# A change to a kernel

A Trainium2 kernel in Tile for eight cores. Each change is traced through the code before it is run; then its result is given, and at the end why.

## The inputs

From the reference program:

~~~python
kernel_name = 'mk_sandwich_d1_jaxref_r8_28a12d'
~~~

The reference program's inputs, by name, type and shape, before any split over the cores:

~~~text
L0_attn_x: bfloat16 [8, 512, 128]
L0_attn_ln_g: bfloat16 [128]
L0_attn_ln_b: bfloat16 [128]
L0_attn_W_in: bfloat16 [128, 512]
L0_attn_conv_w: bfloat16 [256, 1, 4]
L0_attn_conv_b: bfloat16 [256]
L0_attn_W_xp: bfloat16 [256, 40]
L0_attn_W_dt: bfloat16 [8, 256]
L0_attn_dt_bias: bfloat16 [256]
L0_attn_A_log: bfloat16 [256, 16]
L0_attn_D_skip: bfloat16 [256]
L0_attn_W_out: bfloat16 [256, 128]
L0_ffn_W_router: bfloat16 [128, 8]
L0_ffn_b_router: bfloat16 [8]
L0_ffn_W1: bfloat16 [8, 128, 512]
L0_ffn_b1: bfloat16 [8, 512]
L0_ffn_W2: bfloat16 [8, 512, 128]
L0_ffn_b2: bfloat16 [8, 128]
~~~

## The kernel

This version passes the check below. Lines that stand in the diff are not repeated here, as marked.

~~~python
# ... lines 1 to 20 stand in the diff
        tc.sbuf_pool(name="ch", bufs=2) as cp,
# ... lines 22 to 35 stand in the diff
        nc.scalar.dma_start(out=win[:], in_=ins["L0_attn_W_in"][:, :])
        cwr = wp.tile([128, 1024], BF, name="cwr")
        nc.sync.dma_start(
# ... lines 39 to 100 stand in the diff
            S.activation(out_ap, l[:], ACT.Exp, scale=-0.5)
        st = fp.tile([128, NCH, 6], F32, name="st")
# ... lines 103 to 299 stand in the diff
            ri = cp.tile([128, 1], F32, name="ri")
            V.reciprocal(ri[:], sm[:])
# ... lines 302 to 329 stand in the diff
            (recv,) = cc.sems
            cc.remote_dma_broadcast_einops(every[:], mine, remote_sem=recv, repeat="R p f -> S p R f")
            cc.wait_inc(recv, 16, acquire=[every[:]])
        nc.sync.dma_start(
            out=out.rearrange("b (c p) d -> p b c d", p=128),
            in_=every[:].rearrange("p b (c d) -> p b c d", d=128),
        )
~~~

## The check

Each version is built for the chip and then run in the instruction-level simulator with its race detector on. The run must end, and the outputs must be finite and agree with the reference within bounds. A version can fail by a data race, a semaphore race, a deadlock, NaN or inf, wrong values, a read of memory that it has not written, or a refusal by the build. The simulator fills memory that was never written with NaN and refuses most reads of bytes that still belong to an earlier tile. Tile gives a tile its slot at its first write; tiles of one tag take their slots in the order in which the code first writes them, while other ready work may be reordered; a deadlock over slots is found when the kernel is built. The race detector takes semaphore waits and drains, with what follows from them, as order. Queue order serves between TensorE's matmuls and transposes, except in the row-tile case below; on another engine it does not order a compute instruction's write after an earlier compute instruction's read, whatever the distance. It also counts as data races, when nothing orders them, two engines on one PSUM bank and 32-partition quadrant, reads included; two matmuls from different row tiles of one tiling mode into one bank and quadrant; and two Pool instructions in which different Q7 cores both read or both write the same 16 partitions, the cores being counted from each operand's start partition. A wait on an engine's compute instruction covers its earlier compute instructions. Most reads of SBUF or PSUM bytes last written under another tensor's name are refused, padding included.

## Change 1, to the kernel above

~~~diff
--- before.py
+++ after.py
@@ -1,20 +1,22 @@
 import concourse.bass as bass
 from concourse import mybir
-from concourse.kernels.custom_comms.mesh import tile_mesh_allgather_device
 dt = mybir.dt
 F32, F32R, BF, FH = dt.float32, dt.float32r, dt.bfloat16, dt.float16
 ACT = mybir.ActivationFunctionType
 OP = mybir.AluOpType
+ET = mybir.EngineType
 BIG = 1e20
 EPS = 1e-5
 NCH = 4
 T = 128
+LNEXP = "natural_log_exp_and_others"
 def input_shard_spec():
     return {"L0_attn_x": (("core_a", "core_b", "hbm"), None, None)}
 def kernel(tc, ins, outs):
     nc = tc.nc
     out = outs[0]
     x = ins["L0_attn_x"]
+    V, S, G, PE = nc.vector, nc.scalar, nc.gpsimd, nc.tensor
     with (
         tc.sbuf_pool(name="w", bufs=1) as wp,
         tc.sbuf_pool(name="f", bufs=1) as fp,
@@ -22,14 +24,10 @@
         tc.sbuf_pool(name="sc", bufs=3) as sp,
         tc.psum_pool(name="ps", bufs=1) as pp,
         tc.tile_pool(name="dr", bufs=1, space=bass.MemoryType.DRAM) as dp,
+        tc.manual_schedule(engines={ET.PE, ET.Activation, ET.DVE, ET.Pool}),
     ):
-        V, S, G, PE = nc.vector, nc.scalar, nc.gpsimd, nc.tensor
-        def big(name="mm"):
-            return pp.tile([128, 512], F32, name=name, tag="a", bufs=2)
-        def bigB(name="mmb"):
-            return pp.tile([128, 512], F32, name=name, tag="b", bufs=2)
-        def misc(shape, dtype=F32, name="ms"):
-            return pp.tile(shape, dtype, name=name, tag="m", bufs=2)
+        def bank(tag, shape=(128, 512), dtype=F32, bufs=1):
+            return pp.tile(list(shape), dtype, name="ps_" + tag, tag=tag, bufs=bufs)
         x_sb = fp.tile([128, NCH, 128], BF, name="x_sb")
         nc.sync.dma_start(out=x_sb[:], in_=x[0].rearrange("(c p) d -> p c d", p=128))
         win = wp.tile([128, 512], BF, name="win")
@@ -39,62 +37,68 @@
             out=cwr[:],
             in_=ins["L0_attn_conv_w"].rearrange("d o k -> o (d k)").broadcast_to([128, 1024]),
         )
-        rows = wp.tile([8, 128], BF, name="rows")
-        nc.scalar.dma_start(out=rows[0:2, :], in_=ins["L0_attn_conv_b"].rearrange("(h p) -> h p", p=128))
-        nc.scalar.dma_start(out=rows[2:4, :], in_=ins["L0_attn_dt_bias"].rearrange("(h p) -> h p", p=128))
+        rows = wp.tile([6, 128], BF, name="rows")
         nc.scalar.dma_start(out=rows[4:6, :], in_=ins["L0_attn_D_skip"].rearrange("(h p) -> h p", p=128))
-        nc.scalar.dma_start(out=rows[6:7, :], in_=ins["L0_attn_ln_g"].rearrange("(h p) -> h p", p=128))
-        nc.scalar.dma_start(out=rows[7:8, :], in_=ins["L0_attn_ln_b"].rearrange("(h p) -> h p", p=128))
+        nc.sync.dma_start(out=rows[2:3, :], in_=ins["L0_attn_ln_g"].rearrange("(h p) -> h p", p=128))
+        nc.sync.dma_start(out=rows[3:4, :], in_=ins["L0_attn_ln_b"].rearrange("(h p) -> h p", p=128))
+        nc.sync.dma_start(out=rows[0:2, :], in_=ins["L0_attn_conv_b"].rearrange("(h p) -> h p", p=128))
         wxp = wp.tile([128, 2, 40], BF, name="wxp")
         nc.sync.dma_start(out=wxp[:], in_=ins["L0_attn_W_xp"].rearrange("(h p) n -> p h n", p=128))
         wdt = wp.tile([8, 256], BF, name="wdt")
         nc.sync.dma_start(out=wdt[:], in_=ins["L0_attn_W_dt"][:, :])
+        dtrow = wp.tile([1, 256], BF, name="dtrow")
+        nc.sync.dma_start(out=dtrow[:], in_=ins["L0_attn_dt_bias"].rearrange("(o d) -> o d", o=1))
         alog = wp.tile([128, 2, 16], BF, name="alog")
         nc.sync.dma_start(out=alog[:], in_=ins["L0_attn_A_log"].rearrange("(h p) n -> p h n", p=128))
         wout = wp.tile([128, 2, 128], BF, name="wout")
-        nc.sync.dma_start(out=wout[:], in_=ins["L0_attn_W_out"].rearrange("(h p) n -> p h n", p=128))
+        nc.scalar.dma_start(out=wout[:], in_=ins["L0_attn_W_out"].rearrange("(h p) n -> p h n", p=128))
         w1 = wp.tile([128, 8, 512], BF, name="w1")
-        nc.sync.dma_start(out=w1[:], in_=ins["L0_ffn_W1"].rearrange("e i f -> i e f"))
         w1l = wp.tile([128, 8, 512], BF, name="w1l")
-        nc.sync.dma_start(
-            out=w1l[:],
-            in_=ins["L0_ffn_W1"][:, 127:128, :].rearrange("e i f -> i e f").broadcast_to([128, 8, 512]),
-        )
+        wr = wp.tile([128, 8], BF, name="wr")
+        wrl = wp.tile([128, 8], BF, name="wrl")
+        brt = wp.tile([1, 8], BF, name="brt")
         w2 = wp.tile([128, 32, 128], BF, name="w2")
-        nc.sync.dma_start(out=w2[:], in_=ins["L0_ffn_W2"].rearrange("e (f p) d -> p (e f) d", p=128))
         b2 = wp.tile([1, 1024], BF, name="b2")
-        nc.sync.dma_start(out=b2[:], in_=ins["L0_ffn_b2"].rearrange("(o e) d -> o (e d)", o=1))
-        wr = wp.tile([128, 8], BF, name="wr")
-        nc.sync.dma_start(out=wr[:], in_=ins["L0_ffn_W_router"][:, :])
-        wrl = wp.tile([128, 8], BF, name="wrl")
-        nc.sync.dma_start(out=wrl[:], in_=ins["L0_ffn_W_router"][127:128, :].broadcast_to([128, 8]))
-        brt = wp.tile([1, 8], BF, name="brt")
-        nc.sync.dma_start(out=brt[:], in_=ins["L0_ffn_b_router"].rearrange("(o e) -> o e", o=1))
-        dtrow = wp.tile([1, 256], BF, name="dtrow")
-        nc.scalar.dma_start(out=dtrow[:], in_=ins["L0_attn_dt_bias"].rearrange("(o d) -> o d", o=1))
+        def load_ffn():
+            nc.sync.dma_start(out=w1[:], in_=ins["L0_ffn_W1"].rearrange("e i f -> i e f"))
+            nc.sync.dma_start(
+                out=w1l[:],
+                in_=ins["L0_ffn_W1"][:, 127:128, :].rearrange("e i f -> i e f").broadcast_to([128, 8, 512]),
+            )
+            nc.sync.dma_start(out=wr[:], in_=ins["L0_ffn_W_router"][:, :])
+            nc.sync.dma_start(out=wrl[:], in_=ins["L0_ffn_W_router"][127:128, :].broadcast_to([128, 8]))
+            nc.sync.dma_start(out=brt[:], in_=ins["L0_ffn_b_router"].rearrange("(o e) -> o e", o=1))
+            nc.sync.dma_start(out=w2[:], in_=ins["L0_ffn_W2"].rearrange("e (f p) d -> p (e f) d", p=128))
+            nc.sync.dma_start(out=b2[:], in_=ins["L0_ffn_b2"].rearrange("(o e) d -> o (e d)", o=1))
         def sel(out_ap, in_ap, n):
             G.affine_select(
                 out=out_ap, in_=in_ap,
                 pattern=[[0, n], [-1, 128]] if n > 1 else [[-1, 128]],
                 compare_op=OP.is_equal, fill=0.0, base=0, channel_multiplier=1,
             )
+        wz0 = wp.tile([128, 512], BF, name="wz0")
+        V.memset(wz0[:], 0.0)
+        xnT = fp.tile([128, 3 + 512], F32R, name="xnT")
+        V.memset(xnT[:, 0:3].bitcast(F32), 0.0)
+        wxr = wp.tile([128, 2, 128], F32R, name="wxr")
+        V.memset(wxr[:].bitcast(F32), 0.0)
+        epsc = wp.tile([128, 2], F32, name="epsc")
+        V.memset(epsc[:, 0:1], EPS)
+        V.memset(epsc[:, 1:2], EPS * EPS)
+        onesr = wp.tile([1, 128], F32R, name="onesr")
+        V.memset(onesr[:].bitcast(F32), 1.0)
+        onesb = wp.tile([1, 128], BF, name="onesb")
+        V.memset(onesb[:], 1.0)
         onesf = wp.tile([128, 128], F32, name="onesf")
         G.memset(onesf[:], 1.0)
         ident = wp.tile([128, 128], F32, name="ident")
         sel(ident[:], onesf[:], 1)
         identb = wp.tile([128, 128], BF, name="identb")
         G.tensor_copy(identb[:], ident[:])
-        id16 = wp.tile([128, 128], FH, name="id16")
-        G.tensor_scalar(id16[:], ident[:], 16.0, None, op0=OP.mult)
-        onesb = wp.tile([1, 128], BF, name="onesb")
-        G.memset(onesb[:], 1.0)
-        onesr = wp.tile([1, 512], F32R, name="onesr")
-        G.memset(onesr[:].bitcast(F32), 1.0)
-        dtr = wp.tile([1, 256], F32R, name="dtr")
-        G.tensor_copy(dtr[:], dtrow[:])
-        epsc = wp.tile([128, 2], F32, name="epsc")
-        G.memset(epsc[:, 0:1], EPS)
-        G.memset(epsc[:, 1:2], EPS * EPS)
+        pw = bank("h")
+        for i in range(9):
+            PE.matmul(pw[:], lhsT=wz0[:, 0:128], rhs=wz0[:], start=True, stop=True)
+        S.preload_act_table_set(LNEXP)
         def rstd(out_ap, var_ap, w, scale=1.0, b=0):
             l = cp.tile([128, w], F32, name="lnv", tag=f"lnv{w}")
             S.activation(l[:], var_ap, ACT.Ln, bias=epsc[:, b:b + 1], scale=scale)
@@ -103,197 +107,265 @@
         mv = fp.tile([128, NCH, 2], F32, name="mv")
         for c in range(NCH):
             V.bn_stats(st[:, c, :], x_sb[:, c, :])
+        for c in range(NCH):
             V.bn_aggr(mv[:, c, :], st[:, c, :])
         rr = fp.tile([128, NCH], F32, name="rr")
         r1 = fp.tile([128, NCH], F32, name="r1")
         rstd(rr[:], mv[:, :, 1], NCH, scale=1.0 + EPS, b=1)
-        rstd(r1[:], mv[:, :, 1], NCH)
-        xh = fp.tile([128, NCH, 128], F32, name="xh")
-        psx = big("psx")
-        for c in range(NCH):
-            V.tensor_scalar(xh[:, c, :], x_sb[:, c, :], mv[:, c, 0:1], rr[:, c:c + 1], op0=OP.subtract, op1=OP.mult)
-            PE.transpose(psx[:, c * 128:(c + 1) * 128], xh[:, c, :], ident[:])
-        xn0 = fp.tile([128, NCH, 128], BF, name="xn0")
-        for c in range(NCH):
-            G.tensor_scalar(xn0[:, c, :], x_sb[:, c, :], mv[:, c, 0:1], r1[:, c:c + 1], op0=OP.subtract, op1=OP.mult)
-        psv = misc([128, 8], BF, "psv")
-        PE.transpose(psv[:], rows[:], identb[0:8, 0:8])
-        vec = wp.tile([128, 8], F32, name="vec")
-        V.tensor_copy(vec[:], psv[:])
-        convb, dtb, dsk, lng, lnb = vec[:, 0:2], vec[:, 2:4], vec[:, 4:6], vec[:, 6:7], vec[:, 7:8]
         wf = wp.tile([128, 4, 256], F32R, name="wf")
         cwv = cwr[:].rearrange("p (d k) -> p k d", k=4)
         for k in range(4):
             G.tensor_tensor(wf[:, k, :], win[:, 0:256], cwv[:, k, :], op=OP.mult)
         wz = wp.tile([128, 256], F32R, name="wz")
-        G.tensor_copy(wz[:], win[:, 256:512])
-        wxr = wp.tile([128, 2, 128], F32R, name="wxr")
-        G.memset(wxr[:].bitcast(F32), 0.0)
-        G.tensor_copy(wxr[:, :, 0:16], wxp[:, :, 24:40])
-        G.tensor_copy(wxr[:, :, 16:32], wxp[:, :, 8:24])
-        wo = wp.tile([128, 2, 128], F32R, name="wo")
-        G.tensor_copy(wo[:], wout[:])
+        V.tensor_copy(wz[:], win[:, 256:512])
+        xh = fp.tile([128, NCH, 128], F32, name="xh")
+        psx = bank("a", bufs=2)
+        for c in range(NCH):
+            V.tensor_scalar(xh[:, c, :], x_sb[:, c, :], mv[:, c, 0:1], rr[:, c:c + 1], op0=OP.subtract, op1=OP.mult)
+        psv = bank("m", [128, 6], BF)
+        PE.transpose(psv[:], rows[:], identb[0:6, 0:6])
+        vec = wp.tile([128, 6], F32, name="vec")
+        V.tensor_copy(vec[:], psv[:])
+        convb, lng, lnb, dsk = vec[:, 0:2], vec[:, 2:3], vec[:, 3:4], vec[:, 4:6]
+        for c in range(NCH):
+            PE.transpose(psx[:, c * 128:(c + 1) * 128], xh[:, c, :], ident[:])
+        V.tensor_scalar(xnT[:, 3:515], psx[:], lng, lnb, op0=OP.mult, op1=OP.add)
+        rstd(r1[:], mv[:, :, 1], NCH)
+        ea = wp.tile([128, 2, 16], F32, name="ea")
+        S.activation(ea[:], alog[:], ACT.Exp)
+        S.preload_act_table_set("silu_and_others")
+        sz = fp.tile([128, 2, 512], F32, name="sz")
+        xc = fp.tile([128, 2, 512], F32R, name="xc")
+        for h in range(2):
+            ps = bank("b", bufs=2)
+            PE.matmul(ps[:], lhsT=wz[:, h * 128:(h + 1) * 128], rhs=xnT[:, 3:515], start=True, stop=True)
+            S.activation(sz[:, h, :], ps[:], ACT.Silu)
+            ps = bank("a", bufs=2)
+            for k in range(4):
+                PE.matmul(ps[:], lhsT=wf[:, k, h * 128:(h + 1) * 128], rhs=xnT[:, k:k + 512], start=(k == 0), stop=(k == 3))
+            S.activation(xc[:, h, :], ps[:], ACT.Silu, bias=convb[:, h:h + 1])
         wxt = wp.tile([8, 256], BF, name="wxt")
-        pst = misc([8, 256], BF, "pst")
+        pst = bank("m", [8, 256], BF)
         for h in range(2):
             PE.transpose(pst[:, h * 128:(h + 1) * 128], wxp[:, h, 0:8], identb[:])
         V.tensor_copy(wxt[:], pst[:])
         wc = wp.tile([128, 2, 256], F32R, name="wc")
-        psc = big("psc")
+        psc = bank("y")
         for h in range(2):
             PE.matmul(psc[:, h * 256:(h + 1) * 256], lhsT=wxt[:, h * 128:(h + 1) * 128], rhs=wdt[:], start=True, stop=True)
         V.tensor_copy(wc[:].rearrange("p h d -> p (h d)"), psc[:])
-        ea = wp.tile([128, 2, 16], F32, name="ea")
-        S.activation(ea[:], alog[:], ACT.Exp)
+        dtr = wp.tile([1, 256], F32R, name="dtr")
+        V.tensor_copy(dtr[:], dtrow[:])
+        V.tensor_copy(wxr[:, :, 0:16], wxp[:, :, 24:40])
+        V.tensor_copy(wxr[:, :, 16:32], wxp[:, :, 8:24])
+        S.preload_act_table_set(LNEXP)
+        id16 = wp.tile([128, 128], FH, name="id16")
+        G.tensor_scalar(id16[:], ident[:], 16.0, None, op0=OP.mult)
         dA = wp.tile([128, 2, 16, 128], BF, name="dA")
-        for h in range(2):
-            sel(dA[:, h], ea[:, h, :].unsqueeze(2).broadcast_to([128, 16, 128]), 16)
+        def dA_piece(h, g):
+            sel(dA[:, h, g * 4:g * 4 + 4], ea[:, h, g * 4:g * 4 + 4].unsqueeze(2).broadcast_to([128, 4, 128]), 4)
+        dA_piece(0, 0)
+        dA_piece(0, 1)
+        dA_piece(0, 2)
         dD = wp.tile([128, 2, 128], F32R, name="dD")
-        for h in range(2):
-            sel(dD[:, h, :], dsk[:, h:h + 1].broadcast_to([128, 128]), 1)
-        xnT = fp.tile([128, 3 + 512], F32R, name="xnT")
-        G.memset(xnT[:, 0:3].bitcast(F32), 0.0)
-        V.tensor_scalar(xnT[:, 3:515], psx[:], lng, lnb, op0=OP.mult, op1=OP.add)
-        xc = fp.tile([128, 2, 512], F32R, name="xc")
-        for h in range(2):
-            ps = big("pscv")
-            for k in range(4):
-                PE.matmul(ps[:], lhsT=wf[:, k, h * 128:(h + 1) * 128], rhs=xnT[:, k:k + 512], start=(k == 0), stop=(k == 3))
-            S.activation(xc[:, h, :], ps[:], ACT.Silu, bias=convb[:, h:h + 1])
-        sz = fp.tile([128, 2, 512], F32, name="sz")
-        for h in range(2):
-            ps = bigB("psz")
-            PE.matmul(ps[:], lhsT=wz[:, h * 128:(h + 1) * 128], rhs=xnT[:, 3:515], start=True, stop=True)
-            S.activation(sz[:, h, :], ps[:], ACT.Silu)
+        wo = wp.tile([128, 2, 128], F32R, name="wo")
         delta = fp.tile([128, 2, 512], F32, name="delta")
         du = fp.tile([128, 2, 512], F32, name="du")
         dbf = fp.tile([128, 2, 512], BF, name="dbf")
-        for h in range(2):
-            ps = big("psd")
-            for k in range(2):
-                PE.matmul(ps[:], lhsT=wc[:, k, h * 128:(h + 1) * 128], rhs=xc[:, k, :], start=(k == 0), stop=False)
-            PE.matmul(ps[:], lhsT=dtr[0:1, h * 128:(h + 1) * 128], rhs=onesr[:], start=False, stop=True)
-            m = sp.tile([128, 512], F32, name="spm")
+        a0 = fp.tile([128, NCH, 2, 16], F32, name="a0")
+        duT = [None] * NCH
+        pst8 = {}
+        def tsl(c):
+            return slice(c * T, (c + 1) * T)
+        def pre_a(c, tag):
+            ps = bank(tag, [128, 2, T])
+            for h in range(2):
+                for k in range(2):
+                    PE.matmul(ps[:, h, :], lhsT=wc[:, k, h * 128:(h + 1) * 128], rhs=xc[:, k, tsl(c)], start=(k == 0), stop=False)
+                PE.matmul(ps[:, h, :], lhsT=dtr[0:1, h * 128:(h + 1) * 128], rhs=onesr[:], start=False, stop=True)
+            m = cp.tile([128, 2, T], F32, name="spm")
             S.activation(m[:], ps[:], ACT.Abs)
-            e = sp.tile([128, 512], F32, name="spe")
+            e = cp.tile([128, 2, T], F32, name="spe")
             S.activation(e[:], m[:], ACT.Exp, scale=-1.0)
-            l = sp.tile([128, 512], F32, name="spl")
+            l = cp.tile([128, 2, T], F32, name="spl")
             S.activation(l[:], e[:], ACT.Ln, bias=1.0)
-            w = sp.tile([128, 512], F32, name="spw")
-            V.tensor_scalar(w[:], e[:], 1.0, -1.0, op0=OP.add, op1=OP.add)
-            V.tensor_tensor(w[:], e[:], w[:], op=OP.subtract)
-            V.tensor_tensor(l[:], l[:], w[:], op=OP.add)
-            V.scalar_tensor_tensor(delta[:, h, :], ps[:], 0.0, l[:], op0=OP.max, op1=OP.add)
-            V.tensor_tensor(du[:, h, :], delta[:, h, :], xc[:, h, :].bitcast(F32), op=OP.mult)
-            V.tensor_copy(dbf[:, h, :], delta[:, h, :])
-        psC = bigB("psC")
+            pst8[c] = (ps, e, l)
+        def pre_b(c):
+            ps, e, l = pst8[c]
+            lo = cp.tile([128, 2, T], F32, name="splo")
+            V.tensor_scalar(lo[:], e[:], -0.5, 1.0, op0=OP.mult, op1=OP.add)
+            V.tensor_tensor(lo[:], lo[:], e[:], op=OP.mult)
+            V.tensor_tensor(l[:], l[:], e[:], op=OP.min)
+            V.tensor_tensor(l[:], l[:], lo[:], op=OP.max)
+            V.scalar_tensor_tensor(delta[:, :, tsl(c)], ps[:], 0.0, l[:], op0=OP.max, op1=OP.add)
+        def pre_c(c):
+            S.activation(dbf[:, :, tsl(c)], delta[:, :, tsl(c)], ACT.Copy)
+            V.tensor_tensor(du[:, :, tsl(c)], delta[:, :, tsl(c)], xc[:, :, tsl(c)].bitcast(F32), op=OP.mult)
+            if c > 0:
+                V.tensor_tensor(
+                    a0[:, c], ea[:], delta[:, :, c * T:c * T + 1].broadcast_to([128, 2, 16]), op=OP.mult)
+                S.activation(a0[:, c], a0[:, c], ACT.Exp, scale=-1.0)
+            V.memset(dbf[:, :, c * T:c * T + 1], BIG)
+        def pre_d(c, tag):
+            ps = bank(tag, [128, 2, 128])
+            for h in range(2):
+                PE.transpose(ps[:, h, :], du[:, h, tsl(c)], ident[:])
+            t = fp.tile([128, 2, 128], F32R, name=f"duT{c}")
+            S.activation(t[:], ps[:], ACT.Copy)
+            duT[c] = t
+        pre_a(0, "h")
+        psC = bank("b", bufs=2)
         for k in range(2):
             PE.matmul(psC[:], lhsT=wxr[:, k, :], rhs=xc[:, k, :], start=(k == 0), stop=(k == 1))
         ct = fp.tile([16, 512], FH, name="ct")
         S.activation(ct[:], psC[0:16, :], ACT.Copy, scale=1.0 / 16)
         cd = dp.tile([NCH, 16, T], FH, name="cd")
         nc.sync.dma_start(out=cd[:].rearrange("c n t -> n c t"), in_=ct[:].rearrange("n (c t) -> n c t", c=NCH))
-        psBT = misc([128, NCH, 16], F32, "psBT")
+        psBT = bank("e", [128, NCH, 16])
         for c in range(NCH):
             for k in range(2):
-                PE.matmul(psBT[:, c, :], lhsT=xc[:, k, c * T:(c + 1) * T], rhs=wxr[:, k, 16:32], start=(k == 0), stop=(k == 1))
+                PE.matmul(psBT[:, c, :], lhsT=xc[:, k, tsl(c)], rhs=wxr[:, k, 16:32], start=(k == 0), stop=(k == 1))
         bT = fp.tile([128, NCH, 16], F32, name="bT")
         V.tensor_copy(bT[:], psBT[:])
-        a0a = fp.tile([128, 2, NCH - 1, 16], F32, name="a0a")
-        for h in range(2):
-            for c in range(1, NCH):
-                G.tensor_scalar(a0a[:, h, c - 1, :], ea[:, h, :], delta[:, h, c * T:c * T + 1], None, op0=OP.mult)
-        a0 = fp.tile([128, 2, NCH - 1, 16], F32, name="a0")
-        S.activation(a0[:], a0a[:], ACT.Exp, scale=-1.0)
-        G.memset(dbf[:].rearrange("p h (c t) -> p h c t", t=T)[:, :, :, 0:1], BIG)
-        for e in range(8):
-            G.tensor_tensor(w1[:, e, :], w1[:, e, :], w1l[:, e, :], op=OP.subtract)
-        nc.sync.dma_start(out=w1[127:128, :, :], in_=ins["L0_ffn_b1"].rearrange("(o e) f -> o e f", o=1))
-        wrf = wp.tile([128, 8], F32, name="wrf")
-        V.tensor_tensor(wrf[:], wr[:], wrl[:], op=OP.subtract)
-        brf = wp.tile([1, 8], F32, name="brf")
-        V.tensor_copy(brf[:], brt[:])
-        nc.sync.dma_start(out=wrf[127:128, :], in_=brf[:])
-        outb = fp.tile([128, NCH, 128], BF, name="outb")
-        hprev = None
-        for c in range(NCH):
-            ts_ = slice(c * T, (c + 1) * T)
-            crep = cp.tile([128, 16, T], FH, name="crep")
+        dBt = {}
+        def dB_piece(c, g):
+            if g == 0:
+                dBt[c] = cp.tile([128, 16, 128], F32R, name="dB")
+            sel(dBt[c][:, g * 4:g * 4 + 4], bT[:, c, g * 4:g * 4 + 4].unsqueeze(2).broadcast_to([128, 4, 128]), 4)
+        dB_piece(0, 0)
+        dB_piece(0, 1)
+        crep = {}
+        def load_c(c):
+            crep[c] = cp.tile([128, 16, T], FH, name="crep")
             nc.sync.dma_start(
-                out=crep[:].rearrange("p n t -> p (n t)"),
+                out=crep[c][:].rearrange("p n t -> p (n t)"),
                 in_=cd[c:c + 1].rearrange("c n t -> c (n t)").broadcast_to([128, 16 * T]),
             )
-            psT = misc([128, 2, 128], F32, "psT")
+        load_c(0)
+        load_ffn()
+        load_c(1)
+        pre_b(0)
+        pre_c(0)
+        pre_d(0, "m")
+        wrf = wp.tile([128, 8], F32, name="wrf")
+        brf = wp.tile([1, 8], F32, name="brf")
+        xn0 = fp.tile([128, NCH, 128], BF, name="xn0")
+        outb = fp.tile([128, NCH, 128], BF, name="outb")
+        def w1_piece(e):
+            V.tensor_tensor(w1[:, e, :], w1[:, e, :], w1l[:, e, :], op=OP.subtract)
+            if e == 7:
+                nc.sync.dma_start(out=w1[127:128, :, :], in_=ins["L0_ffn_b1"].rearrange("(o e) f -> o e f", o=1))
+        def wr_prep():
+            V.tensor_tensor(wrf[:], wr[:], wrl[:], op=OP.subtract)
+            V.tensor_copy(brf[:], brt[:])
+            nc.sync.dma_start(out=wrf[127:128, :], in_=brf[:])
+        def xn0_piece(c):
+            G.tensor_scalar(xn0[:, c, :], x_sb[:, c, :], mv[:, c, 0:1], r1[:, c:c + 1], op0=OP.subtract, op1=OP.mult)
+        NS = NCH * 8
+        A, B_, H, Q, CAR, PY = {}, {}, {}, {}, {}, {}
+        def sg(s):
+            c, j = divmod(s, 8)
+            return c, j // 4, j % 4
+        def mm_a(s):
+            c, h, g = sg(s)
+            ps = bank("a", bufs=2)
+            for j in range(4):
+                PE.matmul(ps[:, j * T:(j + 1) * T], lhsT=dA[:, h, g * 4 + j, :], rhs=dbf[:, h, tsl(c)], start=True, stop=True)
+            A[s] = ps
+        def exp_a(s):
+            a = sp.tile([128, 512], F32, name="a")
+            S.activation(a[:], A[s][:], ACT.Exp, scale=-1.0)
+            A[s] = a
+        def mm_b(s):
+            c, h, g = sg(s)
+            ps = bank("b", bufs=2)
+            PE.matmul(ps[:], lhsT=duT[c][:, h, :], rhs=dBt[c][:, g * 4:g * 4 + 4, :].rearrange("p n t -> p (n t)"), start=True, stop=(c == 0))
+            if c > 0:
+                PE.matmul(ps[:].rearrange("p (n t) -> p n t", t=T)[:, :, 0], lhsT=identb[:], rhs=CAR[c - 1][:, h, g * 4:g * 4 + 4], start=False, stop=True)
+            B_[s] = ps
+        def scan(s):
+            c, h, g = sg(s)
+            if g == 0:
+                H[(c, h)] = sp.tile([128, 4, 512], F32, name="hs")
+            V.tensor_tensor_scan(H[(c, h)][:, g, :], A[s][:], B_[s][:], 0.0, op0=OP.mult, op1=OP.add)
+            if g == 3 and c + 1 < NCH:
+                if h == 0:
+                    CAR[c] = cp.tile([128, 2, 16], BF, name="carry")
+                V.tensor_tensor(
+                    CAR[c][:, h, :],
+                    H[(c, h)][:].rearrange("p g (n t) -> p (g n) t", t=T)[:, :, T - 1],
+                    a0[:, c + 1, h, :], op=OP.mult)
+        def qmul(s):
+            c, h, g = sg(s)
+            q = sp.tile([128, 4, T], FH, name="q")
+            G.tensor_tensor(q[:].rearrange("p n t -> p (n t)"), H[(c, h)][:, g, :], crep[c][:, g * 4:g * 4 + 4, :].rearrange("p n t -> p (n t)"), op=OP.mult)
+            Q[s] = q
+        def ysum(s):
+            c, h, g = sg(s)
+            if h == 0 and g == 0:
+                PY[c] = bank("y", [128, 2, T])
+            for j in range(4):
+                PE.matmul(PY[c][:, h, :], lhsT=id16[:], rhs=Q[s][:, j, :], start=(g == 0 and j == 0), stop=False)
+            if g == 3:
+                PE.matmul(PY[c][:, h, :], lhsT=dD[:, h, :], rhs=xc[:, h, tsl(c)], start=False, stop=True)
+        P = [dict() for _ in range(NCH)]
+        def stats(src):
+            s6 = cp.tile([128, 6], F32, name="s6")
+            V.bn_stats(s6[:], src)
+            s2 = cp.tile([128, 2], F32, name="s2")
+            V.bn_aggr(s2[:], s6[:])
+            r = cp.tile([128, 1], F32, name="r")
+            rstd(r[:], s2[:, 1:2], 1)
+            return s2, r
+        def p_yz(c):
+            yz = cp.tile([128, 2, T], F32R, name="yz")
+            V.tensor_tensor(yz[:], PY[c][:], sz[:, :, tsl(c)], op=OP.mult)
+            P[c]["yz"] = yz
+        def p_out(c):
+            ps = bank("m", [128, 128])
             for h in range(2):
-                PE.transpose(psT[:, h, :], du[:, h, ts_], ident[:])
-            duT = cp.tile([128, 2, 128], F32R, name="duT")
-            V.tensor_copy(duT[:], psT[:])
-            dB = cp.tile([128, 16, 128], F32R, name="dB")
-            sel(dB[:], bT[:, c, :].unsqueeze(2).broadcast_to([128, 16, 128]), 16)
-            if c > 0:
-                carry = cp.tile([128, 2, 16], BF, name="carry")
-                G.tensor_tensor(carry[:], a0[:, :, c - 1, :], hprev[:], op=OP.mult)
-            hlast = cp.tile([128, 2, 16], F32, name="hlast")
-            psY = misc([128, 2, 128], F32, "psY")
-            for h in range(2):
-                for g in range(4):
-                    psA = big("psA")
-                    for j in range(4):
-                        PE.matmul(psA[:, j * T:(j + 1) * T], lhsT=dA[:, h, g * 4 + j, :], rhs=dbf[:, h, ts_], start=True, stop=True)
-                    a = sp.tile([128, 512], F32, name="a")
-                    S.activation(a[:], psA[:], ACT.Exp, scale=-1.0)
-                    psB = bigB("psB")
-                    PE.matmul(psB[:], lhsT=duT[:, h, :], rhs=dB[:, g * 4:g * 4 + 4, :].rearrange("p n t -> p (n t)"), start=True, stop=(c == 0))
-                    if c > 0:
-                        PE.matmul(psB[:].rearrange("p (n t) -> p n t", t=T)[:, :, 0], lhsT=identb[:], rhs=carry[:, h, g * 4:g * 4 + 4], start=False, stop=True)
-                    hs = sp.tile([128, 512], F32, name="hs")
-                    V.tensor_tensor_scan(hs[:], a[:], psB[:], 0.0, op0=OP.mult, op1=OP.add)
-                    q = sp.tile([128, 4, T], FH, name="q")
-                    G.tensor_tensor(q[:].rearrange("p n t -> p (n t)"), hs[:], crep[:, g * 4:g * 4 + 4, :].rearrange("p n t -> p (n t)"), op=OP.mult)
-                    if c + 1 < NCH:
-                        G.tensor_copy(hlast[:, h, g * 4:g * 4 + 4], hs[:].rearrange("p (n t) -> p n t", t=T)[:, :, T - 1])
-                    for j in range(4):
-                        PE.matmul(psY[:, h, :], lhsT=id16[:], rhs=q[:, j, :], start=(g == 0 and j == 0), stop=False)
-                PE.matmul(psY[:, h, :], lhsT=dD[:, h, :], rhs=xc[:, h, ts_], start=False, stop=True)
-            hprev = hlast
-            yz = cp.tile([128, 2, T], F32R, name="yz")
-            V.tensor_tensor(yz[:], psY[:], sz[:, :, ts_], op=OP.mult)
-            psO = misc([128, 128], F32, "psO")
-            for h in range(2):
-                PE.matmul(psO[:], lhsT=yz[:, h, :], rhs=wo[:, h, :], start=(h == 0), stop=False)
-            PE.matmul(psO[:], lhsT=identb[:], rhs=xn0[:, c, :], start=False, stop=True)
-            def stats(src, name):
-                s6 = cp.tile([128, 6], F32, name="s6")
-                V.bn_stats(s6[:], src)
-                s2 = cp.tile([128, 2], F32, name="s2")
-                V.bn_aggr(s2[:], s6[:])
-                r = cp.tile([128, 1], F32, name="r")
-                rstd(r[:], s2[:, 1:2], 1)
-                return s2, r
-            s2, r = stats(psO[:], "l3")
-            x1 = cp.tile([128, 128], F32, name="x1")
-            V.tensor_scalar(x1[:], psO[:], s2[:, 0:1], r[:], op0=OP.subtract, op1=OP.mult)
+                PE.matmul(ps[:], lhsT=P[c]["yz"][:, h, :], rhs=wo[:, h, :], start=(h == 0), stop=False)
+            PE.matmul(ps[:], lhsT=identb[:], rhs=xn0[:, c, :], start=False, stop=True)
+            P[c]["o"] = ps
+        def p_ln3(c):
+            P[c]["s3"] = stats(P[c]["o"][:])
+        def p_x1(c):
+            s2, r = P[c]["s3"]
+            x1 = sp.tile([128, 128], F32, name="x1")
+            V.tensor_scalar(x1[:], P[c]["o"][:], s2[:, 0:1], r[:], op0=OP.subtract, op1=OP.mult)
             V.tensor_tensor(x1[:], x1[:], x_sb[:, c, :], op=OP.add)
-            s2, r = stats(x1[:], "l4")
+            P[c]["x1"] = x1
+            P[c]["s4"] = stats(x1[:])
+        def p_xf(c):
+            s2, r = P[c]["s4"]
             xf = cp.tile([128, 128], F32, name="xf")
-            G.memset(xf[:, 127:128], 1.0)
-            V.tensor_scalar(xf[:, 0:127], x1[:, 0:127], s2[:, 0:1], r[:], op0=OP.subtract, op1=OP.mult)
-            psF = misc([128, 128], F32, "psF")
-            PE.transpose(psF[:], xf[:], ident[:])
+            V.memset(xf[:, 127:128], 1.0)
+            V.tensor_scalar(xf[:, 0:127], P[c]["x1"][:, 0:127], s2[:, 0:1], r[:], op0=OP.subtract, op1=OP.mult)
+            P[c]["xf"] = xf
+        def p_xt(c):
+            ps = bank("m", [128, 128])
+            PE.transpose(ps[:], P[c]["xf"][:], ident[:])
+            xfb = cp.tile([128, 128], BF, name="xfb")
+            S.activation(xfb[:], ps[:], ACT.Copy)
             xfT = cp.tile([128, 128], F32, name="xfT")
-            V.tensor_copy(xfT[:], psF[:])
-            xfb = cp.tile([128, 128], BF, name="xfb")
-            V.tensor_copy(xfb[:], psF[:])
-            psL = misc([128, 8], F32, "psL")
-            PE.matmul(psL[:], lhsT=xfT[:], rhs=wrf[:], start=True, stop=True)
+            V.tensor_copy(xfT[:], ps[:])
+            P[c]["xfb"], P[c]["xfT"] = xfb, xfT
+        def p_lg(c):
+            ps = bank("m", [128, 8])
+            PE.matmul(ps[:], lhsT=P[c]["xfT"][:], rhs=wrf[:], start=True, stop=True)
+            P[c]["lgp"] = ps
+        def p_r1(c):
             lg = cp.tile([128, 8], F32, name="lg")
-            V.tensor_copy(lg[:], psL[:])
+            V.tensor_copy(lg[:], P[c]["lgp"][:])
             m8 = cp.tile([128, 8], F32, name="m8")
             V.max(m8[:], lg[:])
             nm = cp.tile([128, 1], F32, name="nm")
             V.tensor_scalar(nm[:], m8[:, 0:1], -1.0, None, op0=OP.mult)
             el = cp.tile([128, 8], F32, name="el")
             S.activation(el[:], lg[:], ACT.Exp, bias=nm[:])
+            P[c]["r"] = (lg, m8, el)
+        def p_r2(c):
+            lg, m8, el = P[c]["r"]
             em = cp.tile([128, 8], F32, name="em")
             sm = cp.tile([128, 1], F32, name="sm")
             V.scalar_tensor_tensor(em[:], lg[:], m8[:, 1:2], el[:], op0=OP.is_ge, op1=OP.mult, accum_out=sm[:])
@@ -302,28 +374,121 @@
             wt = cp.tile([128, 8], F32, name="wt")
             V.tensor_scalar(wt[:], em[:], ri[:], None, op0=OP.mult)
             dW = cp.tile([128, 8, 128], BF, name="dW")
-            sel(dW[:], wt[:].unsqueeze(2).broadcast_to([128, 8, 128]), 8)
-            ye = cp.tile([128, 8, 128], BF, name="ye")
-            for eh in range(2):
-                psE = pp.tile([128, 4, 128], F32, name="psE", tag="e")
-                PE.matmul(psE[:].rearrange("p e d -> p (e d)"), lhsT=onesb[:], rhs=b2[:, eh * 512:(eh + 1) * 512], start=True, stop=False)
-                for e4 in range(4):
-                    e = eh * 4 + e4
-                    psH = pp.tile([128, 4, 128], F32, name="psH", tag="h")
-                    for f in range(4):
-                        PE.matmul(psH[:, f, :], lhsT=w1[:, e, f * 128:(f + 1) * 128], rhs=xfb[:], start=True, stop=True)
-                    hr = sp.tile([128, 4, 128], BF, name="hr")
-                    S.activation(hr[:], psH[:], ACT.Relu)
-                    for f in range(4):
-                        PE.matmul(psE[:, e4, :], lhsT=hr[:, f, :], rhs=w2[:, e * 4 + f, :], start=False, stop=(f == 3 and e4 == 3))
-                S.activation(ye[:, eh * 4:eh * 4 + 4, :], psE[:], ACT.Copy)
-            psM = misc([128, 128], F32, "psM")
+            P[c]["wt"], P[c]["dW"] = wt, dW
+        def p_dw(c, g):
+            sel(P[c]["dW"][:, g * 4:g * 4 + 4], P[c]["wt"][:, g * 4:g * 4 + 4].unsqueeze(2).broadcast_to([128, 4, 128]), 4)
+        def p_l1(c, e, tag="h", eng="S"):
+            ps = bank(tag, [128, 4, 128], bufs=2 if tag in "ab" else 1)
+            for f in range(4):
+                PE.matmul(ps[:, f, :], lhsT=w1[:, e, f * 128:(f + 1) * 128], rhs=P[c]["xfb"][:], start=True, stop=True)
+            hr = sp.tile([128, 4, 128], BF, name="hr")
+            if eng == "S":
+                S.activation(hr[:], ps[:], ACT.Relu)
+            else:
+                V.tensor_scalar(hr[:], ps[:], 0.0, None, op0=OP.max)
+            P[c]["hr", e] = hr
+        def p_l2(c, e):
+            eh, e4 = divmod(e, 4)
+            if e4 == 0:
+                ps = bank("e", [128, 4, 128])
+                P[c]["E", eh] = ps
+                PE.matmul(ps[:].rearrange("p e d -> p (e d)"), lhsT=onesb[:], rhs=b2[:, eh * 512:(eh + 1) * 512], start=True, stop=False)
+            ps = P[c]["E", eh]
+            for f in range(4):
+                PE.matmul(ps[:, e4, :], lhsT=P[c]["hr", e][:, f, :], rhs=w2[:, e * 4 + f, :], start=False, stop=(f == 3 and e4 == 3))
+        def p_ye(c, eh):
+            if eh == 0:
+                P[c]["ye"] = cp.tile([128, 8, 128], BF, name="ye")
+            S.activation(P[c]["ye"][:, eh * 4:eh * 4 + 4, :], P[c]["E", eh][:], ACT.Copy)
+        def p_cmb(c):
+            ps = bank("m", [128, 128])
             for e in range(8):
-                PE.matmul(psM[:], lhsT=dW[:, e, :], rhs=ye[:, e, :], start=(e == 0), stop=(e == 7))
-            s2, r = stats(psM[:], "l5")
+                PE.matmul(ps[:], lhsT=P[c]["dW"][:, e, :], rhs=P[c]["ye"][:, e, :], start=(e == 0), stop=(e == 7))
+            P[c]["M"] = ps
+            P[c]["s5"] = stats(ps[:])
+        def p_fin(c):
+            s2, r = P[c]["s5"]
             of = cp.tile([128, 128], F32, name="of")
-            V.tensor_scalar(of[:], psM[:], s2[:, 0:1], r[:], op0=OP.subtract, op1=OP.mult)
-            V.tensor_tensor(outb[:, c, :], of[:], x1[:], op=OP.add)
+            V.tensor_scalar(of[:], P[c]["M"][:], s2[:, 0:1], r[:], op0=OP.subtract, op1=OP.mult)
+            V.tensor_tensor(outb[:, c, :], of[:], P[c]["x1"][:], op=OP.add)
+        prog = {}
+        def at(s, fn, *a):
+            prog.setdefault(s, []).append((fn, a))
+        for i, (h, g) in enumerate([(0, 3), (1, 0), (1, 1), (1, 2), (1, 3)]):
+            at(i, dA_piece, h, g)
+        at(0, dB_piece, 0, 2)
+        at(1, dB_piece, 0, 3)
+        for c, s0, tg in ((1, 0, "h"), (2, 2, "e"), (3, 4, "h")):
+            at(s0, pre_a, c, tg)
+            at(s0 + 1, pre_b, c)
+            at(s0 + 2, pre_c, c)
+            at(s0 + 3, pre_d, c, "m")
+        for c in range(1, NCH):
+            for g in range(4):
+                at(8 * (c - 1) + 4 + g, dB_piece, c, g)
+            if c >= 2:
+                at(8 * (c - 1) + 2, load_c, c)
+        for h in range(2):
+            at(3 + h, lambda h=h: sel(dD[:, h, :], dsk[:, h:h + 1].broadcast_to([128, 128]), 1))
+        at(5, lambda: S.activation(wo[:], wout[:], ACT.Copy))
+        for c in range(NCH):
+            at(6 + c, xn0_piece, c)
+        for e in range(8):
+            at(4 + e, w1_piece, e)
+        at(12, wr_prep)
+        for c in range(NCH):
+            sl = 8 * c + 7
+            at(sl + 2, p_yz, c)
+            at(sl + 3, p_out, c)
+            at(sl + 3, p_ln3, c)
+            at(sl + 4, p_x1, c)
+            at(sl + 5, p_xf, c)
+            at(sl + 6, p_xt, c)
+            at(sl + 7, p_lg, c)
+            last = c == NCH - 1
+            if not last:
+                for e in range(8):
+                    at(sl + 7 + e, p_l1, c, e)
+                    at(sl + 8 + e, p_l2, c, e)
+                    if e % 4 == 3:
+                        at(sl + 8 + e, p_ye, c, e // 4)
+                at(sl + 7, p_r1, c)
+                at(sl + 8, p_r2, c)
+                at(sl + 9, p_dw, c, 0)
+                at(sl + 10, p_dw, c, 1)
+                at(sl + 16, p_cmb, c)
+                at(sl + 17, p_fin, c)
+            else:
+                tags = ["h", "a", "b", "a", "b", "h", "a", "b"]
+                for e in range(8):
+                    at(sl + 7 + e, p_l1, c, e, tags[e], "S" if e % 2 == 0 else "V")
+                    at(sl + 9 + e, p_l2, c, e)
+                    if e % 4 == 3:
+                        at(sl + 9 + e, p_ye, c, e // 4)
+                at(sl + 7, p_r1, c)
+                at(sl + 8, p_r2, c)
+                at(sl + 9, p_dw, c, 0)
+                at(sl + 9, p_dw, c, 1)
+                at(sl + 17, p_cmb, c)
+                at(sl + 17, p_fin, c)
+        mm_a(0)
+        exp_a(0)
+        mm_b(0)
+        mm_a(1)
+        for s in range(0, max(max(prog), NS + 2) + 1):
+            if s + 1 < NS:
+                mm_b(s + 1)
+            if s + 2 < NS:
+                mm_a(s + 2)
+            if s + 1 < NS:
+                exp_a(s + 1)
+            if 0 <= s - 2 < NS:
+                ysum(s - 2)
+            if s < NS:
+                scan(s)
+                qmul(s)
+            for fn, a in prog.get(s, []):
+                fn(*a)
         every = fp.tile([128, 8, NCH * 128], BF, name="every")
         mine = outb[:].rearrange("p c d -> p (c d)")
         with tc.collective(replica_groups=[list(range(8))], shared_outs=[every[:]], sems=1) as cc:
~~~

### Trace

1. The diff, in order.
   - Header: an unused import goes; `LNEXP` and `ET` appear. `tc.manual_schedule` fixes the order on PE, Activation, DVE and Pool.
   - `bank(tag)` replaces three PSUM helpers. Tags are a and b (2 each) and h, m, e, y (1 each).
   - Loads: `rows` is repacked to [6,128], and `load_ffn` defers the large weights.
   - Memsets move to DVE, `onesr` shrinks to [1,128], and nine warm-up matmuls go into `pw`.
   - The prologue is reordered. dA, dB and the softplus are cut into pieces (`pre_a` to `pre_d`).
   - The scan becomes a pipeline over s = 0..31. `hs` becomes [128,4,512], and the carry is made on DVE.
   - The tail per chunk is split into `p_*` pieces, placed by `at`.

2. PSUM space. Tags a and b give 4 banks; h, m, e and y give 4 more. The total is 8 of 8, and every shape is at most 2 KiB per partition. It fits exactly.

3. SBUF. `hs` grows from 6 to 24 KiB. The old `spm/spe/spl/spw` in `sp` (24 KiB) become four cp tags of 1 KiB × 2, or 8 KiB. The total is roughly sp 38, cp 46, w 50 and f 40 KiB, about 175. The Trainium skill's SBUF page gives about 208 KiB usable. The margin is wide.

4. Rows and vec. Conv_b fills rows 0:2, ln_g 2, ln_b 3 and D 4:6. `convb, lng, lnb, dsk` take columns 0:2, 2:3, 3:4 and 4:6. `identb[0:6, 0:6]` fits, and the bf16 transpose writes six elements, an even count. All six rows have a writer.

5. Is dA or dB read before its piece is written?
   - Pieces (0,0), (0,1) and (0,2) of dA precede the loop. `mm_a(2)` runs at s=0 and `mm_a(3)` at s=1, with piece (0,3) placed at 0. `mm_a(4)` at s=2 follows piece (1,0) at 1, and `mm_a(7)` at s=5 follows piece (1,3) at 4.
   - For dB, `mm_b(2)` at s=1 follows its piece at 0, and `mm_b(3)` at s=2 follows its piece at 1.
   - For chunk 1, pieces land at 4..7 and `mm_b(8)` at s=7. Chunk 2's first piece at s=12 reuses chunk 0's slot, last read by `mm_b(7)` at s=6. Chunk 3 at 20 follows `mm_b(15)` at 14.
   Each read has an earlier writer.

6. The carry. `scan(3)` writes `CAR[0][:, 0]` from `a0[:, 1]`, which `pre_c(1)` made at step 2. `mm_b(8)` at s=7 is issued before `scan(7)`, but it reads only h=0, groups 0:4. h=1 is first read by `mm_b(12)` at s=11, after `scan(7)`. `"p g (n t) -> p (g n) t"` has steps 512 = 4 × 128, so 16 values result, matching `a0[:, c + 1, h, :]`. The value is the old product, and the first column's BIG still makes the decay zero there. The carry is right.

7. Does any single-buffer PSUM tag close a cycle under fixed order?
   - y: `psc` is copied out early. `PY[c]` is first written at s=8c+2, while `p_yz(c-1)` reads at 8c+1. The last `ysum` of a chunk is at sl+2, issued before `prog[s]`, so `p_yz` sees all of it.
   - m: `pre_d` at 3, 5, 7; `p_out` at 10, 18, 26, 34, read through 11, 19, 27, 35; `p_xt` at 13, 21, 29, 37; `p_lg` at 14, 22, 30, 38 with `p_r1` in the same step; `p_cmb` at 23, 31, 39, 48 with its last read at 24, 32, 40, 48. No lifetimes overlap.
   - e: `psBT` is copied; `pre_a(2)` runs at 2 and `pre_b(2)` at 3; chunk 0's expert half spans 15..18, the next 19..22, chunk 1 from 23. `p_l2` precedes `p_ye` in a step.
   - h: `pre_a` at 0 and 4 is read by `pre_b` at 1 and 5; `p_l1` starts at 14, and each use is emptied by its Relu.
   No cycle appears.

8. Two-buffer tags. At step s, `mm_a(s+2)` needs the bank that `exp_a(s)` emptied at step s-1. `mm_b(s+1)` needs the one that `scan(s-1)` emptied. In chunk 3, `p_l1` takes a and b from step 39, after s=31 ended. These close.

9. SBUF slots.
   - `q` has 3: `ysum(s-2)` is issued before `qmul(s)`, and `q(s)` takes the slot of s-3.
   - `hr` has 3: in chunk 3, step 40 issues `p_l2(3,0)` before `p_l1(3,2)`, by registration order.
   - `x1` has 3: made at 11, 19, 27, 35; the last reuses the slot of the first, finished at 24.
   - `xfb` has 2: chunk 0's last `p_l1` is at 21 and chunk 2's write at 29.
   - The `s2`/`r` sequence is s3(0), s4(0), s3(1), s4(1), s5(0) at 23, s3(2) at 26; each predecessor two back is already read.
   - `crep` chunk 2 at step 10 follows `qmul(7)`, and `carry` chunk 2 at 19 follows `mm_b(15)`.
   No slot depends on a later instruction.

10. Accumulation bits. In `pre_a`, `psBT` and PY, two or more groups share a bank, but each closes before the next start. The PSUM page of the Trainium skill says a first matmul clears bits, not data, so completed halves survive. The expert bank starts once over its 512 columns with the b2 bias and then only adds; matmuls interleaved with it go to other banks. Sums hold.

11. Do ACT and DVE collide on one bank? `p_xt` reads `ps` with `S.activation` and then `V.tensor_copy`. Both name the same tile, and Tile serializes two engines on one bank of a tensor. In `pre_b`, DVE's read of `ps` sits behind `l`, which descends from the Abs read. Both pairs are ordered.

12. Softplus. `lo` is e − e²/2, and ln(1+e) is clamped between it and e. Both bound log1p for e in (0,1], so the value stays accurate for small e. `ps` is the only PSUM input of the last op.

13. Remaining writers. `dbf` gets ACT's copy before the DVE memset of column c·T. `wrf` row 127 comes at step 12 and is read at 14. The w1 pieces at 4..11, with b1 at the end, precede `p_l1` at 14. `wo` at 5, dD at 3 and 4 and xn0 at 6..9 precede `ysum(3)` at s=5 and `p_out(0)` at 10. Pool touches no PSUM, and its operands all start at partition 0.

14. Loop end. The last key is 48. At 47 come `p_l2(3,7)` and `p_ye`, and at 48 `p_cmb` and `p_fin`, so all four chunks of `outb` are written before the collective.

15. Weighing. No trip shows a missing writer, open bank or slot cycle. The riskiest new access is the one-bank m tag under fixed engine order, closed by the step numbers in 7. What remains is the builder's treatment of `manual_schedule` around the collective and of the preload names, which the printed lines do not show failing. A pass is the forecast.

Verdict before the run: it passes the check (chance of passing: 82 in 100).

### Result

The version passed the check.

## Why change 1 passed

A near version read memory that it had not written, or went out of bounds:

~~~text
concourse.bass_interp.WorkerFailure: Worker process crashed during simulation: 1 (exit code 1), 2 (exit code 1), 3 (exit code 1), 4 (exit code 1), 5 (exit code 1), 6 (exit code 1), 7 (exit code 1), 8 (exit code 1)
Worker 1 raised RuntimeError: Attempt to read data for sbuf tensor dA_251 (id: 48) accessed memory that's uninitialized
(The other workers' errors are in this exception's `raised`, and on stderr.)
~~~

From that version to this one:

~~~diff
--- before.py
+++ after.py
@@ -167,4 +167,5 @@
         dA_piece(0, 0)
         dA_piece(0, 1)
+        dA_piece(0, 2)
         dD = wp.tile([128, 2, 128], F32R, name="dD")
         wo = wp.tile([128, 2, 128], F32R, name="wo")
@@ -414,5 +415,5 @@
         def at(s, fn, *a):
             prog.setdefault(s, []).append((fn, a))
-        for i, (h, g) in enumerate([(0, 2), (0, 3), (1, 0), (1, 1), (1, 2), (1, 3)]):
+        for i, (h, g) in enumerate([(0, 3), (1, 0), (1, 1), (1, 2), (1, 3)]):
             at(i, dA_piece, h, g)
         at(0, dB_piece, 0, 2)
@@ -429,5 +430,5 @@
                 at(8 * (c - 1) + 2, load_c, c)
         for h in range(2):
-            at(5, lambda h=h: sel(dD[:, h, :], dsk[:, h:h + 1].broadcast_to([128, 128]), 1))
+            at(3 + h, lambda h=h: sel(dD[:, h, :], dsk[:, h:h + 1].broadcast_to([128, 128]), 1))
         at(5, lambda: S.activation(wo[:], wout[:], ACT.Copy))
         for c in range(NCH):
~~~

The place most easily broken is the order inside one trip of the loop. `mm_a(s + 2)` is issued before `for fn, a in prog.get(s, [])`, so a dA piece placed at step s comes after the matmul of that trip. The rule comes from the code, and from the check's refusal to read memory never written.

`mm_a(2)` runs at s=0 and reads `dA[:, 0, 8..11]`, which only `dA_piece(0, 2)` writes. Here that call stands before the loop, so pieces (0,3) to (1,3) fall at 0 to 4, each one step ahead of `mm_a(3)` to `mm_a(7)` at 1 to 5.

The near version placed (0,2) at 0 and the rest at 1 to 5, each behind its reader. Its message names `dA_251` as uninitialized. It does not name the reader, which is likely `mm_a(2)`, the first in the code's order.

The near version also placed both dD halves at 5, while `ysum(3)` at s=5 reads `dD[:, 0, :]` before that trip's program. The run does not show that second fault: the message names only dA. `at(3 + h, ...)` puts the halves at 3 and 4; `ysum(7)` reads the second at s=9.

On a chip. No chip run of this version is shown, and a pass in the simulator leaves that open.

The trace in hindsight. The forecast was right. Step 5 decided it: it compares `mm_a` trips 2, 3, 4 and 7 with the place of their dA pieces, the order that the near version broke. Step 13 does the same for dD against "`ysum(3)` at s=5". Step 7, with the m tag that step 15 called the riskiest access, recounts correctly, but the near failure lay in dA instead. Not one step is false. Step 15's doubt about `manual_schedule` and the preload names rested on unprinted builder behaviour; the pass settles it for the build and the simulator only.

To carry over. When a hand-ordered pipeline hangs producer pieces on loop steps, compare each piece's step with its first reader's trip and with which of the two is issued first inside a trip; equal steps are too late where the reader stands ahead of the piece list.
